# A change to a kernel

A Trainium2 kernel in raw Bass for eight cores. Each change is traced through the code before it is run; then its result is given, and at the end why.

## The inputs

From the reference program:

~~~python
kernel_name = 'mk_decoder_preln_d1_seqx_r2_6950f6'
~~~

The reference program's inputs, by name, type and shape, before any split over the cores:

~~~text
x: float32 [16, 100, 512]
ctx_1024: float32 [16, 722, 512]
L0_attn_qkv_w: float32 [1536, 512]
L0_attn_qkv_b: float32 [1536]
L0_attn_out_w: float32 [512, 512]
L0_attn_out_b: float32 [512]
L0_attn_decay_alpha: float32 [16]
L0_xattn_W_qkv: float32 [512, 1536]
L0_xattn_W_proj: float32 [512, 512]
L0_xattn_b_proj: float32 [512]
L0_ffn_router_w: float32 [16, 512]
L0_ffn_router_b: float32 [16]
L0_ffn_expert_w: float32 [16, 512, 512]
~~~

## The kernel

This version passes the check below. Parts that the changes do not touch are left out, as marked.

~~~python
from contextlib import ExitStack
import concourse.bass as bass
from concourse import mybir
F32 = mybir.dt.float32
F16 = mybir.dt.float16
ALU = mybir.AluOpType
ACT = mybir.ActivationFunctionType
AX = mybir.AxisListType
P = 128
NCORES = 8
B, T, D = 16, 100, 512
LB = B // NCORES
NTK = LB * T
S = 722
H, HD = 16, 32
E = 16
KD = D // P
HB = P // HD
# ... lines 19 to 26 left out
WS = 64.0
SCALE = float(HD) ** -0.5
LN_EPS = 1e-5
EPS = 1e-10
BIG = 3.0e38
PR = 4
PV_LAG = PR - 1
# ... lines 34 to 44 stand in the diff
    return sum(n for _, _, n in PIECES[:piece + 1])
def chunks_of(piece):
    return range(chunks_to(piece) - PIECES[piece][2], chunks_to(piece))
NH = 7
STEPS = [(u, c) for u in range(NU) for c in range(NC)]
# ... lines 50 to 70 stand in the diff
    for _k, _unit in enumerate(_units):
        for _part in range(_parts):
            FILL_AT.setdefault(POINTS[_i + _k * _parts + _part], []).append((_unit, _part, _parts))
for _point, _units in (
        ("tail1", [("E", 4)]), ("tail2", [("X", 1)]), ("tail3", [("E", 5)]), ("tail4", [("T", 1), ("E", 6)]),
        ("tail5", [("R", 1)]), ("tail6", [("G", 1), ("I", 1)])):
# ... lines 77 to 83 left out
FILL = [unit for units in FILL_AT.values() for unit, part, _ in units if part == 0]
FILL_NO = {unit: i for i, unit in enumerate(FILL)}
# ... lines 86 to 93 left out
FULL = list(range(NH, E))
EBANKS = (0, 4, 6, 2)
def decoder_layer(nc, x_in, ctx_in, qkv_w, out_w, xqkv_w, xproj_w, router_w, expert_w, qk_bias, row_bias, decay,
                  ident_in, dist_in, ones_in, y_out):
    gate_dram = nc.dram_tensor("gate_scratch", [LB, E, T], F32, kind="Internal").ap()
    with ExitStack() as stack:
# ... lines 100 to 103 left out
        def at(name, shape, dt):
            n = mybir.dt.size(dt)
            for s in shape[1:]:
                n *= s
            t = nc.alloc_sbuf_tensor_at(name, shape, dt, offset=cursor[0])
            cursor[0] += -(-n // 32) * 32
            assert cursor[0] <= base + room, (name, cursor[0] - base - room)
            return t
# ... lines 112 to 115 left out
        def sem(name):
            return stack.enter_context(nc.semaphore(name))
        ident = at("ident", [P, P], F32)
        rows = at("rows", [T, 3 * D + E], F32)
        vb_row, ob_row, pb_row = (rows[:, i * D:(i + 1) * D] for i in range(3))
        rb_row = rows[:, 3 * D:3 * D + E]
        decay_row = at("decay_row", [T, H], F32)
        qkb_col = at("qkb_col", [P, 2 * KD], F32)
        X = at("X", [T, LB, D], F32)
        xn = ring("xn", LB, [T, D], F32)
        x2e = xn
        nT_hi, nT_lo = pair("nT", [P, KD, NTK])
        attT_hi, attT_lo = pair("attT", [P, KD, NTK])
        qx_hi, qx_lo = pair("qx", [P, KD, NTK])
        router_raw = at("router_raw", [P, KD, E], F32)
        rT_hi, rT_lo = pair("rT", [P, KD, E])
        eps_col = at("eps_col", [P, 1], F32)
        stats, mv = at("stats", [T, LB, 6], F32), at("mv", [T, LB, 2], F32)
# ... lines 134 to 140 stand in the diff
        lg, rep = (at(n, [T, LB, E + 2], F32) for n in ("lg", "rep"))
        top8 = at("top8", [T, LB, 8], F32)
        mask, ex, gate = (at(n, [T, LB, E], F32) for n in ("mask", "ex", "gate"))
        gsum = at("gsum", [T, LB, 8], F32)
        gateT = ring("gateT", LB, [E, T], F32)
        raw = ring("raw", NRAW, [P, KD * D], F32)
        wop_hi, wop_lo = pair("wop", [P, KD, D])
        ew = [None] * ESLOTS
        first = cursor[0]
        wqkv_hi, wqkv_lo = pair("wqkv", [P, 3, KD, D])
# ... lines 151 to 162 left out
        for i, old in enumerate(("wx0", "ctx0", "wx1", "VA0", "wx2")):
            first = cursor[0]
# ... lines 165 to 176 left out
        first = cursor[0]
# ... lines 178 to 184 left out
        first = cursor[0]
# ... lines 186 to 197 left out
        qT, kT = at("qT", [P, KD, NTK], F32), at("kT", [P, KD, NTK], F32)
        probs = ring("probs", LB, [T, HB, KD * T], F32)
        pT = ring("pT", LB, [T, HB, KD * T], F32)
        decay_bias = at("decay_bias", [T, HB, KD * T], F32)
        V1 = ring("V1", LB, [T, D], F32)
        neg_dist = at("neg_dist", [T, T], F32)
        assert cursor[0] <= end
        cursor[0] = end
        psum = stack.enter_context(nc.psum_tensor("psum", [P, BANKS, 512], F32))
# ... lines 207 to 217 stand in the diff
                self.bn, self.var, self.log, self.rec, self.shift, self.xn, self.tr, self.hi, self.lo, self.bias = (
                    sem(f"ln{n}_{s}") for s in ("bn", "var", "log", "rec", "shift", "xn", "tr", "hi", "lo", "bias"))
        ln1, ln2, ln3 = Norm(1), Norm(2), Norm(3)
        ln1_xn1, k_ev, vb_ld = sem("ln1_xn1"), sem("k_ev"), sem("vb_ld")
        qk_mm, qk_ev, v_mm, v_ev = sem("qk_mm"), sem("qk_ev"), sem("v_mm"), sem("v_ev")
        s1_mm, s1_t, s1_max, s1_sub, s1_exp, s1_sum, s1_rec, s1_nrm = (
            sem(f"s1_{n}") for n in ("mm", "t", "max", "sub", "exp", "sum", "rec", "nrm"))
        pT_tr, pT_ev, o1_mm, o1_hi, o1_lo = sem("pT_tr"), sem("pT_ev"), sem("o1_mm"), sem("o1_hi"), sem("o1_lo")
        out_mm, res1, q_mm, q_hi, q_lo = sem("out_mm"), sem("res1"), sem("q_mm"), sem("q_hi"), sem("q_lo")
        fill_mm, fill_hi, fill_free, plain_ev = sem("fill_mm"), sem("fill_hi"), sem("fill_free"), sem("plain_ev")
        ones_ld, qs_ld = sem("ones_ld"), sem("qs_ld")
        ks_ld = [sem(f"ks_ld{p}") for p in range(NU // 2)]
        max_mm, max_rd, max_tr, max_ev = sem("max_mm"), sem("max_rd"), sem("max_tr"), sem("max_ev")
        st_mm, p_exp, p_los, pv_mm = sem("st_mm"), sem("p_exp"), sem("p_los"), sem("pv_mm")
        nrm, att_rd, at_tr, at_hi, at_lo = sem("nrm"), sem("att_rd"), sem("at_tr"), sem("at_hi"), sem("at_lo")
        lg_set, top_dve, lg_exp, x2e_set = (sem(n) for n in ("lg_set", "top_dve", "lg_exp", "x2e_set"))
        gate_out, gate_ld = sem("gate_out"), [[sem(f"gate_ld{b}_{part}") for part in range(2)] for b in range(LB)]
        half_mm, half_mul, plain_mul = sem("half_mm"), sem("half_mul"), sem("plain_mul")
        e_mm, e_mul, e_add, y_st = sem("e_mm"), sem("e_mul"), sem("e_add"), sem("y_st")
        STACK_DMAS = 3
        TOP_STEPS = 16
        def need(eng, s, v):
            if v > 0:
                eng.wait_ge(s, v)
        def filled(eng, unit):
            if unit[0] == "E":
                eng.wait_ge(plain_ev, unit[1] + 1)
            else:
                eng.wait_ge(fill_free, LATER.index(unit) + 1)
        def is_split(eng, piece, kd=None):
# ... lines 248 to 269 left out
        def raw_of(piece):
            n = PIECES[piece][2]
            w = S if n < KD else D
            return raw[piece % NRAW][:, 0:n * w].rearrange("p (k n) -> p k n", k=n)
# ... lines 274 to 309 left out
        def bank(i, n=P, cols=512):
            return psum[0:n, i, 0:cols]
# ... lines 312 to 315 left out
        def fill_bank(unit):
            return FILL_NO[unit] % 2
# ... lines 318 to 320 left out
        ATTEND_BANK, OUT_BANK, LN2_BANK, Q_BANKS, WARM_UP_BANK = 2, 6, 4, (2, 3, 4, 5), 7
# ... lines 322 to 325 left out
        def _(sp):
            def load(piece):
                if piece >= NRAW:
                    is_split(sp, piece - NRAW)
                name, k, n = PIECES[piece]
# ... lines 331 to 344 stand in the diff
            sp.dma_start(qkb_col[:], qk_bias).then_inc(qkb_ld, 16)
            load(2)
            sp.dma_start(vb_row, row_bias[:, 0:D]).then_inc(vb_ld, 16)
            for piece in range(3, PIECE["xqkv", 2] + 1):
                load(piece)
            sp.dma_start(rows[:, D:], row_bias[:, D:]).then_inc(rows_ld, 16)
            sp.dma_start(router_raw[:], router_w).then_inc(router_ld, 16)
            for piece in range(PIECE["wo", 0], PIECE["ctx1", 1] + 1):
                load(piece)
            def stack_queries():
                for r, part in enumerate((qx_hi, qx_lo, qx_hi)):
                    sp.dma_start(QS[HD * r:HD * r + HD, :, :, :], part[:]).then_inc(qs_ld, 16)
            def stack_keys(p):
                filled(sp, ("K", 2 * p + 1, 1))
                if p >= 2:
                    sp.wait_ge(st_mm, (2 * p - 2) * NC)
                two = slice(2 * p % 4, 2 * p % 4 + 2)
                for r, part in enumerate((k_hi, k_hi, k_lo)):
                    sp.dma_start(KS[p % 2][HD * r:HD * r + HD, :, :, :], part[:, two, :]).then_inc(ks_ld[p], 16)
            sp.wait_ge(o1_mm, LB)
            for p in range(2):
                sp.dma_start(KS[p][SROWS:SROWS + 1, :, :, :], ones_in).then_inc(ones_ld, 16)
# ... lines 367 to 401 left out
        def _(pool):
# ... lines 403 to 411 left out
            def add_bias(st, b, bias):
                normalisation(pool, st, b)
                pool.tensor_tensor(X[:, b, :], X[:, b, :], bias, ALU.add).then_inc(st.bias, 1)
# ... lines 415 to 418 left out
            def subtract_max(m):
                pool.wait_ge(s1_max, m + 1)
                with_heads(m, sm_max, ALU.add).then_inc(s1_sub, 1)
            def scale_probs(m):
                pool.wait_ge(s1_rec, m + 1)
                with_heads(m, sm_sum, ALU.mult).then_inc(s1_nrm, 1)
            def split(chunk):
                piece, kd = CHUNKS[chunk]
                if chunk not in ON_POOL:
                    return
                if first_of_engine(chunk):
                    split_place_free(pool, piece)
                pool.wait_ge(split_hi, chunk + 1)
                hi, lo = split_of(piece)
                pool.tensor_tensor(lo[:, kd, :], raw_of(piece)[:, kd, :], hi[:, kd, :],
                                   ALU.subtract).then_inc(split_lo_pool, 1)
            for k in range(2):
                for chunk in chunks_of(PIECE["ctx0", k]):
                    split(chunk)
# ... lines 438 to 451 stand in the diff
            pool.wait_ge(o1_mm, LB)
            pool.memset(VA[1][:, :, :, HD:HD + 1], 1.0).then_inc(pad_set, 1)
            for r in range(PR):
                pool.memset(P_hi[r][:, HB * T:], 0.0).then_inc(pad_set, 1)
                pool.memset(P_lo[r][:, HB * T:], 0.0).then_inc(pad_set, 1)
            for b in range(LB):
                add_bias(ln2, b, pb_row)
            def add_parts(u):
                pool.wait_ge(nrm, 3 * u + 3)
                need(pool, at_tr, u - 1)
                pool.tensor_tensor(att2[u % 2][:], av_hi[:], av_lo[:], ALU.add).then_inc(att_rd, 1)
# ... lines 463 to 474 left out
            def add_expert(i, cols):
# ... lines 476 to 478 left out
                pool.tensor_tensor(a, a, t, ALU.add).then_inc(e_add, 1)
            pool.wait_ge(gate_ld[0][0], 16)
            filled(pool, ("I", 0))
            for e in range(NH):
# ... lines 483 to 485 left out
                pool.tensor_tensor(t, t, g, ALU.mult).then_inc(plain_mul, 1)
                pool.wait_ge(plain_mul, e + 1)
                need(pool, e_add, e)
                pool.tensor_tensor(acc[:, :, tokens(0)], acc[:, :, tokens(0)], t, ALU.add).then_inc(e_add, 1)
# ... lines 490 to 493 left out
            for e in FULL[:-1]:
                pool.wait_ge(e_mul, e - NH + 1)
                add_expert(add_no(e), slice(0, NTK))
        @block.scalar
# ... lines 498 to 506 stand in the diff
                last = act.activation(split_of(piece)[0][:, kd, :], raw_of(piece)[:, kd, :], ACT.Copy,
                                      scale=weight_scale(piece))
                last.then_inc(split_hi, 1)
            def split_piece(name, k=0):
                for chunk in chunks_of(PIECE[name, k]):
                    split(chunk)
            def inverse_std(st, b):
                act.wait_ge(st.var, b + 1)
                act.activation(log_var[:, b:b + 1], mv[:, b, 1:2], ACT.Ln, bias=eps_col[0:T, 0:1]).then_inc(st.log, 1)
                act.wait_ge(st.log, b + 1)
                act.activation(rstd[:, b:b + 1], log_var[:, b:b + 1], ACT.Exp, scale=-0.5).then_inc(st.rec, 1)
            def normalised(st, b):
                act.wait_ge(st.shift, b + 1)
                act.activation(xn[b][:], X[:, b, :], ACT.Identity, bias=shift[:, b:b + 1],
                               scale=rstd[:, b:b + 1]).then_inc(st.xn, 1)
            def turned_hi(st, b, bk):
                act.wait_ge(st.tr, b + 1)
# ... lines 524 to 555 stand in the diff
                act.wait_ge(s1_sub, m + 1)
                act.activation(pr, pr, ACT.Exp).then_inc(s1_exp, 1)
            def turned_probs(m):
                b, hf = m // 2, m % 2
                for j2 in range(2):
                    act.wait_ge(pT_tr, 2 * m + j2 + 1)
                    act.activation(pT[b][:, 2 * hf + j2, :], bank(turn_bank(m, j2), T, KD * T),
                                   ACT.Copy).then_inc(pT_ev, 1)
            def attended_hi(b):
                act.wait_ge(o1_mm, b + 1)
                act.activation(attT_hi[:, :, tokens(b)], blocks(ATTEND_BANK + b, width=T), ACT.Copy).then_inc(o1_hi, 1)
            def evacuate(point):
                for unit in EVACUATE_AT.get(point, []):
                    i, bk = FILL_NO[unit], fill_bank(unit)
                    if unit[0] not in "KVTE":
                        continue
                    act.wait_ge(fill_mm, i + 1)
                    if unit[0] == "E":
                        e = unit[1]
                        need(act, e_add, e - len(plain) + 1)
                        act.wait_ge(st_mm, (NU - 2) * NC)
                        act.activation(plain[e % len(plain)][:], blocks(bk, width=T), ACT.Copy).then_inc(plain_ev, 1)
                        continue
                    if unit[0] == "K":
                        _, u, hf = unit
                        if u >= 4:
                            act.wait_ge(ks_ld[u // 2 - 2], 16 * STACK_DMAS)
                        act.activation(k_hi[:, u % 4, SH * hf:SH * hf + SH], bank(bk, P, SH), ACT.Copy,
                                       scale=1.0 / WS).then_inc(fill_hi, 1)
                    elif unit[0] == "V":
                        _, b, c = unit
                        if c == 0:
                            act.wait_ge(pad_set, 1 if b == 0 else 2)
                        act.activation(VA[b][0:CS[c], c, :, 0:HD], blocks(bk, CS[c], H, HD), ACT.Copy,
                                       scale=1.0 / WS).then_inc(fill_hi, 1)
# ... lines 591 to 630 stand in the diff
                act.activation(QS[SROWS:SROWS + 1, :, f, tokens(b)],
                               psum[SROWS:SROWS + 1, 2, 0:HB * T].rearrange("o (j t) -> o j t", j=HB),
                               ACT.Copy).then_inc(max_ev, 1)
            def attended_again_hi(u):
                b, f = u // KD, u % KD
                act.wait_ge(at_tr, u + 1)
                act.activation(attT_hi[:, f, tokens(b)], psum[:, 6 + u % 2, 300:300 + T], ACT.Copy).then_inc(at_hi, 1)
# ... lines 638 to 643 left out
            for n in range(NSTEP):
# ... lines 645 to 651 left out
                act.activation(P32[r][0:m, :], bank(4 + n % 2, m, HB * T), ACT.Exp, scale=SCALE).then_inc(p_exp, 1)
# ... lines 653 to 673 left out
        def _(dve):
            def split(chunk):
                piece, kd = CHUNKS[chunk]
                if chunk in ON_POOL:
                    return
                if first_of_engine(chunk):
                    split_place_free(dve, piece)
                dve.wait_ge(split_hi, chunk + 1)
                hi, lo = split_of(piece)
                dve.scalar_tensor_tensor(out=lo[:, kd, :], in0=raw_of(piece)[:, kd, :], scalar=weight_scale(piece),
                                         in1=hi[:, kd, :], op0=ALU.mult, op1=ALU.subtract).then_inc(split_lo, 1)
            def split_piece(name, k=0):
                for chunk in chunks_of(PIECE[name, k]):
                    split(chunk)
            def statistics(st, b):
                dve.bn_stats(stats[:, b, :], X[:, b, :]).then_inc(st.bn, 1)
                dve.wait_ge(st.bn, b + 1)
                dve.bn_aggr(mv[:, b, :], stats[:, b, :]).then_inc(st.var, 1)
            def scale_shift(st, b):
                dve.wait_ge(st.rec, b + 1)
                dve.scalar_tensor_tensor(out=shift[:, b:b + 1], in0=mv[:, b, 0:1], scalar=-1.0, in1=rstd[:, b:b + 1],
                                         op0=ALU.mult, op1=ALU.mult).then_inc(st.shift, 1)
            def turned_lo(st, b, bk):
                dve.wait_ge(st.hi, b + 1)
                dve.scalar_tensor_tensor(out=nT_lo[:, :, tokens(b)], in0=blocks(bk, width=T), scalar=1.0,
# ... lines 699 to 713 stand in the diff
            for kd in range(KD // 2, KD):
                split(chunks_of(PIECE["qkv", 0])[kd])
            dve.wait_ge(sp_act, 1)
            dve.tensor_scalar(softplus[:, 1, :], softplus[:, 1, :], 1.0, None, ALU.add).then_inc(sp_dve, 1)
            dve.memset(lg[:], BIG).then_inc(lg_set, 1)
            dve.wait_ge(sp_act, 2)
# ... lines 720 to 735 stand in the diff
                                         op1=ALU.add).then_inc(v_ev, 1)
            def half(hf):
                return slice(hf * H // 2, (hf + 1) * H // 2)
            def by_head(b):
                return probs[b][:].rearrange("q j (f k) -> q (j f) k", f=KD)
            def logits(m):
                b, hf = m // 2, m % 2
                dve.wait_ge(s1_mm, b + 1)
                j, bk = slice(2 * hf, 2 * hf + 2), SCORE_BANK + 2 * hf
                dve.scalar_tensor_tensor(out=probs[b][:, j, :], in0=psum[0:T, bk:bk + 2, 0:KD * T], scalar=SCALE,
                                         in1=decay_bias[:, j, :], op0=ALU.mult, op1=ALU.add).then_inc(s1_t, 1)
# ... lines 747 to 751 left out
            def invert_sums(m):
                b, hf = m // 2, m % 2
                dve.wait_ge(s1_exp, m + 1)
                dve.tensor_reduce(sm_sum[b][:, half(hf)], by_head(b)[:, half(hf), :], AX.X, ALU.add).then_inc(s1_sum, 1)
                dve.wait_ge(s1_sum, m + 1)
                dve.reciprocal(sm_sum[b][:, half(hf)], sm_sum[b][:, half(hf)]).then_inc(s1_rec, 1)
            def attended_lo(b):
                dve.wait_ge(o1_hi, b + 1)
                dve.scalar_tensor_tensor(out=attT_lo[:, :, tokens(b)], in0=blocks(ATTEND_BANK + b, width=T), scalar=1.0,
                                         in1=attT_hi[:, :, tokens(b)], op0=ALU.mult, op1=ALU.subtract).then_inc(o1_lo, 1)
# ... lines 762 to 779 left out
            def evacuate(point):
                for unit in EVACUATE_AT.get(point, []):
# ... lines 782 to 805 left out
                    elif kind == "X":
                        b = unit[1]
                        dve.wait_ge(ln2.bias, b + 1)
                        last = dve.scalar_tensor_tensor(out=X[:, b, :], in0=bank(bk, T), scalar=1.0 / WS,
                                                        in1=X[:, b, :], op0=ALU.mult, op1=ALU.add)
                    elif kind == "R":
                        b = unit[1]
                        dve.wait_ge(rows_ld, 16)
# ... lines 814 to 820 left out
                    last.then_inc(fill_free, 1)
                    if kind == "X":
                        filled(dve, unit)
                        statistics(ln3, unit[1])
# ... lines 825 to 852 stand in the diff
            dve.scalar_tensor_tensor(out=rT_lo[:], in0=router_raw[:], scalar=WS, in1=rT_hi[:], op0=ALU.mult,
                                     op1=ALU.subtract).then_inc(router_split, 1)
            split_piece("xqkv", 0)
# ... lines 856 to 878 stand in the diff
                dve.tensor_reduce(negm[:, h:h + 1], psum[0:T, bk:bk + 2, 0:SH], AX.XY, ALU.max,
                                  negate=True).then_inc(max_rd, 1)
            def normalise(u):
                pv = psum[0:T, 6 + u % 2, 0:HB * VW].rearrange("q (j w) -> q j w", w=VW)
                dve.wait_ge(pv_mm, (u + 1) * NC)
                need(dve, att_rd, u)
                dve.reciprocal(rden[:].unsqueeze(2), pv[:, :, HD:HD + 1]).then_inc(nrm, 1)
                dve.wait_ge(nrm, 3 * u + 1)
                scale = rden[:].unsqueeze(2).to_broadcast([T, HB, HD])
                dve.tensor_tensor(av_hi[:], pv[:, :, 0:HD], scale, ALU.mult).then_inc(nrm, 1)
                dve.tensor_tensor(av_lo[:], pv[:, :, HD + 1:VW], scale, ALU.mult).then_inc(nrm, 1)
            def attended_again_lo(u):
                b, f = u // KD, u % KD
                dve.wait_ge(at_hi, u + 1)
                dve.scalar_tensor_tensor(out=attT_lo[:, f, tokens(b)], in0=psum[:, 6 + u % 2, 300:300 + T], scalar=1.0,
                                         in1=attT_hi[:, f, tokens(b)], op0=ALU.mult, op1=ALU.subtract).then_inc(at_lo, 1)
# ... lines 895 to 973 left out
            for e in FULL:
# ... lines 975 to 977 left out
                if e < E - 1:
                    dve.wait_ge(e_mm, e - NH + 1)
                    src = psum[:, bk:bk + 2, 0:2 * NTK].rearrange("p k (f t) -> p k f t", f=2)
                    multiply(add_no(e), e, src, slice(0, NTK)).then_inc(e_mul, 1)
            for half in range(2):
# ... lines 983 to 988 left out
                src = psum[:, EBANKS[(len(FULL) - 1) % 4] + half, 0:2 * NTK].rearrange("p (f t) -> p f t", f=2)
                dve.tensor_tensor(t, src, g, ALU.mult).then_inc(e_mul, 1)
                dve.wait_ge(e_mul, len(FULL) + half)
                dve.wait_ge(e_add, i)
                dve.tensor_tensor(acc[:, ks, :], acc[:, ks, :], t, ALU.add).then_inc(e_add, 1)
        @block.tensor
        def _(pe):
            def product(dst, stationary, moving, arrive=None, part=0, parts=1):
                n = 0
                for kd in range(KD):
                    if arrive is not None and n * parts // (3 * KD) == part:
                        arrive(kd)
                    for a, b in split3(*stationary(kd), *moving(kd)):
                        if n * parts // (3 * KD) == part:
                            mm = pe.matmul(dst, a, b, start=(n == 0), stop=(n == 3 * KD - 1), skip_group_check=parts > 1)
                        n += 1
                return mm
# ... lines 1006 to 1010 left out
                normalisation(pe, st, b)
                transposes(blocks(bk, width=T), xn[b]).then_inc(st.tr, 1)
            def arriving(name, k=0):
# ... lines 1014 to 1032 stand in the diff
                        arriving("qkv", 2) if b == 0 else None).then_inc(v_mm, 1)
            def scores(b):
                for f in range(KD):
                    for j in range(HB):
                        r = slice(HD * j, HD * j + HD)
# ... lines 1038 to 1077 left out
            def fill(point):
# ... lines 1079 to 1126 left out
            pe.wait_ge(qk_ev, KD)
            pe.wait_ge(k_ev, KD)
            scores(0)
            values(0)
            values(1)
# ... lines 1132 to 1157 stand in the diff
            for f in range(KD):
                w = slice(f * P, f * P + P)
# ... lines 1160 to 1166 stand in the diff
                if j == 0:
                    pe.wait_ge(ks_ld[u // 2], 16 * STACK_DMAS)
                need(pe, max_rd, h if h >= HB else h - HB + 2)
                need(pe, max_ev, u)
                for i in range(2):
                    mm = pe.matmul(bank(max_bank(h) + i, T, SH), QS[0:SROWS, j, f, tokens(b)],
# ... lines 1173 to 1182 stand in the diff
                b, f = u // KD, u % KD
                m, r = CS[c], n % PR
                if n == 0:
                    pe.wait_ge(pad_set, 2 + 2 * PR)
# ... lines 1187 to 1191 left out
                for j in range(HB):
# ... lines 1193 to 1195 left out
                    mm = pe.matmul(psum[:, 6 + u % 2, o:o + HD + 1], P_lo[r][0:m, q], VA[b][0:m, c, h, 0:HD + 1],
                                   start=False, stop=(c == NC - 1), skip_group_check=True)
                mm.then_inc(pv_mm, 1)
            def turn_attended(u):
# ... lines 1200 to 1205 stand in the diff
                fill(f"M{j}")
            turn_max(0)
            fill("M4")
            pe.wait_ge(ones_ld, 32)
            for n in range(NSTEP):
# ... lines 1211 to 1221 left out
                    scores_for_max((u + 1) * HB + c)
                if c == 5 and u > 0:
                    turn_attended(u - 1)
                if n >= PV_LAG:
# ... lines 1226 to 1233 stand in the diff
                weighted_values(n)
# ... lines 1235 to 1244 stand in the diff
                    pe.wait_ge(half_mul, HALF_BANKS.index(bk) + 1)
                is_split(pe, PIECE["expert", e])
                expert(e, lambda nb: psum[:, bk, nb * T:nb * T + T], tokens(1)).then_inc(half_mm, 1)
            for i, e in enumerate(FULL):
# ... lines 1249 to 1254 left out
                else:
                    pe.wait_ge(half_mul, max(k + 1 for k, bank in enumerate(HALF_BANKS) if bank in (bk, bk + 1)))
# ... lines 1257 to 1259 left out
def kernel(x, ctx_1024, L0_attn_qkv_w, L0_attn_qkv_b, L0_attn_out_w, L0_attn_out_b, L0_attn_decay_alpha,
# ... lines 1261 to 1266 left out
    def by_rows(w, parts=1):
# ... lines 1268 to 1300 left out
    parts = [got.results[c]["y"].reshape(P, KD, LB, T).transpose(2, 3, 1, 0).reshape(LB, T, D) for c in range(NCORES)]
    return np.concatenate(parts, axis=0)
~~~

## The check

Each version is built for the chip and then run in the instruction-level simulator with its race detector on. The run must end, and the outputs must be finite and agree with the reference within bounds. A version can fail by a data race, a semaphore race, a deadlock, NaN or inf, wrong values, a read of memory that it has not written, or a refusal by the build. The simulator fills memory that was never written with NaN and refuses most reads of bytes that still belong to an earlier tile.

## Change 1, to the kernel above

~~~diff
--- before.py
+++ after.py
@@ -34,11 +34,13 @@
 NRAW = 4
 ESLOTS = 7
 BANKS = 8
-WARM_UP = 20
-IDLE_PRODUCTS = 3
+WARM_UP = 15
+WARM_BETWEEN = 3
+IDLE_PRODUCTS = 5
 PIECES = [("qkv", 0, KD), ("qkv", 1, KD), ("qkv", 2, KD), ("ctx0", 0, KD // 2), ("ctx0", 1, KD // 2), ("xqkv", 1, KD),
           ("xqkv", 2, KD), ("wo", 0, KD), ("xqkv", 0, KD), ("ctx1", 0, KD // 2), ("ctx1", 1, KD // 2), ("wp", 0, KD)]
 PIECES += [("expert", e, KD) for e in range(E)]
+HALVED = [("qkv", 0), ("qkv", 1), ("qkv", 2), ("xqkv", 1)]
 CHUNKS = [(i, kd) for i, (_, _, n) in enumerate(PIECES) for kd in range(n)]
 PIECE = {(name, k): i for i, (name, k, _) in enumerate(PIECES)}
 def chunks_to(piece):
@@ -50,21 +52,23 @@
 STD_AT, NORM_AT, TURN_AT, ROUTE_AT = (5, 2), (5, 3), (5, 4), (6, 0)
 def after(step, n):
     return STEPS[STEPS.index(step) + n]
-IDLE_AT = ((5, 1), (5, 2), (5, 3))
+IDLE_AT = {(5, 1): ("T", 0), (5, 2): ("T", 0), (5, 3): ("T", 0), (5, 5): ("R", 0)}
+IDLE_TAIL = {"tail4": (("T", 1), 10), "tail6": (("G", 1), 8)}
 POINTS = [f"M{j}" for j in range(HB + 1)] + STEPS
 DEALT = [
-    ("M0", 2, [("K", 4, 0), ("K", 4, 1)]),
-    ("M4", 1, [("K", 5, 0)]),
-    ((0, 0), 2, [("K", 5, 1), ("V", 1, 0), ("K", 6, 0), ("K", 6, 1), ("K", 7, 0), ("K", 7, 1)]),
+    ("M0", 2, [("K", 5, 0), ("K", 5, 1)]),
+    ("M4", 1, [("V", 1, 0)]),
+    ((0, 0), 3, [("K", 6, 0), ("K", 6, 1), ("K", 7, 0), ("K", 7, 1)]),
     ((2, 0), 3, [("V", 1, 1), ("V", 1, 2), ("V", 1, 3), ("V", 1, 4), ("V", 1, 5)]), ((4, 3), KD, [("X", 0)]),
     (TURN_AT, 1, [("T", 0)]), (ROUTE_AT, 1, [("R", 0)]), ((6, 1), 2, [("E", 0), ("E", 1), ("E", 2)]),
     ((7, 1), 1, [("G", 0), ("I", 0)]), ((7, 3), 2, [("E", 3)]),
 ]
 FILL_AT = {}
 for _point, _units in (
-        ("F1", [("K", 0, 0), ("K", 0, 1)]), ("F2", [("K", 1, 0)]), ("F3", [("K", 1, 1)]), ("F4", [("V", 0, 0)]),
-        ("F5", [("V", 0, 1)]), ("F6", [("V", 0, 2)]), ("F7", [("V", 0, 3)]), ("F8", [("V", 0, 4), ("K", 2, 0)]),
-        ("F9", [("K", 2, 1)]), ("F10", [("K", 3, 0), ("K", 3, 1), ("V", 0, 5)])):
+        ("F1", [("K", 0, 0)]), ("F2", [("K", 0, 1)]), ("F3", [("K", 1, 0)]), ("F4", [("K", 1, 1)]), ("F5", [("K", 2, 0)]),
+        ("F6", [("K", 2, 1)]), ("F7", [("V", 0, 0)]), ("F8", [("V", 0, 1)]), ("F9", [("V", 0, 2)]), ("F10", [("V", 0, 3)]),
+        ("F11", [("V", 0, 4), ("K", 3, 0)]), ("F12", [("K", 3, 1)]),
+        ("F13", [("V", 0, 5), ("K", 4, 0), ("K", 4, 1)])):
     FILL_AT[_point] = [(unit, 0, 1) for unit in _units]
 for _first, _parts, _units in DEALT:
     _i = POINTS.index(_first)
@@ -134,7 +138,8 @@
         log_var, rstd, shift = (at(n, [T, LB], F32) for n in ("log_var", "rstd", "shift"))
         softplus = at("softplus", [T, 3, H], F32)
         sm_max, sm_sum = ring("sm_max", LB, [T, H], F32), ring("sm_sum", LB, [T, H], F32)
-        negm = at("negm", [T, LB * H], F32)
+        negm = at("negm", [T, LB * H], F16)
+        ident16 = at("ident16", [T, T], F16)
         att2 = ring("att2", 2, [T, HB, HD], F32)
         av_hi, av_lo = at("av_hi", [T, HB, HD], F32), at("av_lo", [T, HB, HD], F32)
         rden = at("rden", [T, HB], F32)
@@ -207,11 +212,11 @@
         x_ld, ident_ld, rows_ld, qkb_ld, dist_ld, router_ld = (
             sem(f"{n}_ld") for n in ("x", "ident", "rows", "qkb", "dist", "router"))
         decay_ld = sem("decay_ld")
-        first_ld = sem("first_ld")
+        half_ld = {PIECE[piece]: sem("half_ld_{}{}".format(*piece)) for piece in HALVED}
         raw_ld = [sem(f"raw_ld{i}") for i in range(NRAW)]
         split_hi, split_lo, split_lo_pool, router_split = (
             sem(n) for n in ("split_hi", "split_lo", "split_lo_pool", "router_split"))
-        zeros_set, eps_set, pad_set = (sem(f"{n}_set") for n in ("zeros", "eps", "pad"))
+        zeros_set, eps_set, pad_set, ident_set = (sem(f"{n}_set") for n in ("zeros", "eps", "pad", "ident"))
         sp_dve, sp_act, decay_set = sem("sp_dve"), sem("sp_act"), sem("decay_set")
         class Norm:
             def __init__(self, n):
@@ -331,14 +336,19 @@
                 src = {"qkv": qkv_w, "xqkv": xqkv_w, "expert": expert_w, "wo": out_w, "wp": xproj_w,
                        "ctx0": ctx_in[0], "ctx1": ctx_in[1]}[name]
                 src = src[k] if name in ("qkv", "xqkv", "expert") else src
+                if piece in half_ld:
+                    half = slice(0, KD // 2)
+                    sp.dma_start(raw_of(piece)[:, half, :], src[:, half, :]).then_inc(half_ld[piece], 16)
+                    half = slice(KD // 2, KD)
+                    sp.dma_start(raw_of(piece)[:, half, :], src[:, half, :]).then_inc(raw_ld[piece % NRAW], 16)
+                    return
                 if name.startswith("ctx"):
                     src = src[:, k * n:(k + 1) * n, :]
                 sp.dma_start(raw_of(piece), src).then_inc(raw_ld[piece % NRAW], 16)
-            sp.dma_start(X[:], x_in).then_inc(x_ld, 16)
-            first, halves = raw_of(0), (slice(0, KD // 2), slice(KD // 2, KD))
-            sp.dma_start(first[:, halves[0], :], qkv_w[0][:, halves[0], :]).then_inc(first_ld, 16)
+            for b in range(LB):
+                sp.dma_start(X[:, b, :], x_in[:, b, :]).then_inc(x_ld, 16)
             sp.dma_start(ident[:], ident_in).then_inc(ident_ld, 16)
-            sp.dma_start(first[:, halves[1], :], qkv_w[0][:, halves[1], :]).then_inc(raw_ld[0], 16)
+            load(0)
             sp.dma_start(decay_row[:], decay).then_inc(decay_ld, 16)
             sp.dma_start(neg_dist[:], dist_in).then_inc(dist_ld, 16)
             load(1)
@@ -438,14 +448,14 @@
             subtract_max(0)
             subtract_max(1)
             scale_probs(0)
+            scale_probs(1)
             subtract_max(2)
-            scale_probs(1)
             subtract_max(3)
-            scale_probs(2)
             pool.wait_ge(rows_ld, 16)
             add_bias(ln1, 0, ob_row)
+            scale_probs(2)
+            add_bias(ln1, 1, ob_row)
             scale_probs(3)
-            add_bias(ln1, 1, ob_row)
             for k in range(2):
                 for chunk in chunks_of(PIECE["ctx1", k]):
                     split(chunk)
@@ -498,9 +508,9 @@
         def _(act):
             def split(chunk):
                 piece, kd = CHUNKS[chunk]
-                if chunk == 0:
-                    act.wait_ge(first_ld, 16)
-                elif kd == 0 or chunk == KD // 2:
+                if kd == 0 and piece in half_ld:
+                    act.wait_ge(half_ld[piece], 16)
+                elif kd == 0 or kd == KD // 2 and piece in half_ld:
                     act.wait_ge(raw_ld[piece % NRAW], 16 * (piece // NRAW + 1))
                 if kd == 0:
                     split_place_free(act, piece)
@@ -524,32 +534,40 @@
                 act.activation(nT_hi[:, :, tokens(b)], blocks(bk, width=T), ACT.Copy).then_inc(st.hi, 1)
             act.preload_act_table_set("natural_log_exp_and_others")
             act.wait_ge(eps_set, 1)
-            for b in range(LB):
-                inverse_std(ln1, b)
+            def split_half(name, k, half):
+                for chunk in chunks_of(PIECE[name, k])[half * KD // 2:(half + 1) * KD // 2]:
+                    split(chunk)
+            inverse_std(ln1, 0)
             normalised(ln1, 0)
-            for kd in range(KD // 2):
-                split(chunks_of(PIECE["qkv", 0])[kd])
-            for b in range(LB):
-                turned_hi(ln1, b, 2 + b)
-            for kd in range(KD // 2, KD):
-                split(chunks_of(PIECE["qkv", 0])[kd])
+            inverse_std(ln1, 1)
+            turned_hi(ln1, 0, 2)
+            split_half("qkv", 0, 0)
+            turned_hi(ln1, 1, 3)
+            split_half("qkv", 0, 1)
             act.wait_ge(sp_dve, 1)
             act.activation(softplus[:, 1, :], softplus[:, 0, :], ACT.Exp).then_inc(sp_act, 1)
+            split_half("qkv", 1, 0)
             act.wait_ge(sp_dve, 2)
             act.activation(softplus[:, 2, :], softplus[:, 1, :], ACT.Ln).then_inc(sp_act, 1)
-            split_piece("qkv", 1)
+            split_half("qkv", 1, 1)
             def qk_out(i):
                 act.wait_ge(qk_mm, i + 1)
                 src = psum[:, 4 + i % 4, 0:NTK]
-                act.activation(qT[:, i, :], src, ACT.Identity, bias=qkb_col[:, i:i + 1],
-                               scale=1.0 / WS).then_inc(qk_ev, 1)
+                turned, done = (qT, qk_ev) if i < KD else (kT, k_ev)
+                act.activation(turned[:, i % KD, :], src, ACT.Identity, bias=qkb_col[:, i:i + 1],
+                               scale=1.0 / WS).then_inc(done, 1)
             act.wait_ge(qkb_ld, 16)
             qk_out(0)
             qk_out(1)
-            split_piece("qkv", 2)
+            split_half("qkv", 2, 0)
             qk_out(2)
             qk_out(3)
+            split_half("qkv", 2, 1)
+            qk_out(4)
+            qk_out(5)
             split_piece("ctx0", 0)
+            qk_out(6)
+            qk_out(7)
             split_piece("ctx0", 1)
             def exponentials(m):
                 pr = probs[m // 2][:, m % 2 * HB // 2:(m % 2 + 1) * HB // 2, :]
@@ -591,40 +609,45 @@
                     else:
                         act.activation(nT_hi[:, :, tokens(unit[1])], blocks(bk, width=T), ACT.Copy).then_inc(fill_hi, 1)
             split_piece("xqkv", 1)
+            split_piece("xqkv", 2)
+            evacuate("F1")
             exponentials(0)
-            split_piece("xqkv", 2)
+            evacuate("F2")
             exponentials(1)
-            evacuate("F1")
+            evacuate("F3")
             turned_probs(0)
+            evacuate("F4")
+            turned_probs(1)
             exponentials(2)
-            evacuate("F2")
-            turned_probs(1)
+            evacuate("F5")
+            split_piece("wo")
             exponentials(3)
-            evacuate("F3")
+            evacuate("F6")
             attended_hi(0)
-            evacuate("F4")
+            evacuate("F7")
             turned_probs(2)
-            split_piece("wo")
-            evacuate("F5")
+            split_piece("xqkv", 0)
+            evacuate("F8")
             turned_probs(3)
-            split_piece("xqkv", 0)
-            evacuate("F6")
+            split_piece("ctx1", 0)
+            evacuate("F9")
+            split_piece("ctx1", 1)
             attended_hi(1)
-            split_piece("ctx1", 0)
-            evacuate("F7")
+            evacuate("F10")
             for b in range(LB):
                 inverse_std(ln2, b)
             for b in range(LB):
                 normalised(ln2, b)
-            evacuate("F8")
+            evacuate("F11")
             for b in range(LB):
                 turned_hi(ln2, b, LN2_BANK + b)
-            split_piece("ctx1", 1)
-            evacuate("F9")
+            evacuate("F12")
             for f in range(KD):
                 act.wait_ge(q_mm, f + 1)
                 act.activation(qx_hi[:, f, :], bank(Q_BANKS[f], P, NTK), ACT.Copy, scale=1.0 / WS).then_inc(q_hi, 1)
-            evacuate("F10")
+            evacuate("F13")
+            act.wait_ge(ident_ld, 16)
+            act.activation(ident16[:], ident[0:T, 0:T], ACT.Copy).then_inc(ident_set, 1)
             def max_out(u):
                 b, f = u // KD, u % KD
                 act.wait_ge(max_tr, u + 1)
@@ -699,15 +722,15 @@
                                          in1=nT_hi[:, :, tokens(b)], op0=ALU.mult, op1=ALU.subtract).then_inc(st.lo, 1)
             dve.memset(qx_hi[:], 0.0).then_inc(zeros_set, 1)
             dve.wait_ge(x_ld, 16)
-            for b in range(LB):
-                statistics(ln1, b)
+            statistics(ln1, 0)
             scale_shift(ln1, 0)
+            dve.wait_ge(x_ld, 32)
+            statistics(ln1, 1)
             dve.wait_ge(ln1.rec, 2)
             dve.tensor_scalar(xn[1][:], X[:, 1, :], mv[:, 1, 0:1], rstd[:, 1:2], ALU.subtract, ALU.mult).then_inc(ln1_xn1, 1)
-            for kd in range(KD // 2):
-                split(chunks_of(PIECE["qkv", 0])[kd])
             for b in range(LB):
                 turned_lo(ln1, b, 2 + b)
+                split(chunks_of(PIECE["qkv", 0])[b])
             dve.wait_ge(decay_ld, 16)
             dve.scalar_tensor_tensor(out=softplus[:, 0, :], in0=decay_row[:], scalar=-1.0, in1=decay_row[:], op0=ALU.mult,
                                      op1=ALU.min).then_inc(sp_dve, 1)
@@ -720,16 +743,7 @@
             dve.scalar_tensor_tensor(out=softplus[:, 0, :], in0=decay_row[:], scalar=0.0, in1=softplus[:, 2, :],
                                      op0=ALU.max, op1=ALU.add).then_inc(sp_dve, 1)
             split_piece("qkv", 1)
-            dve.wait_ge(qkb_ld, 16)
-            def keys_out(i):
-                dve.wait_ge(qk_mm, i + 1)
-                dve.tensor_scalar(kT[:, i - KD, :], psum[:, 4 + i % 4, 0:NTK], 1.0 / WS, qkb_col[:, i:i + 1], ALU.mult,
-                                  ALU.add).then_inc(k_ev, 1)
-            for kd in range(KD):
-                split(chunks_of(PIECE["qkv", 2])[kd])
-                if kd % 2 == 1:
-                    keys_out(KD + kd - 1)
-                    keys_out(KD + kd)
+            split_piece("qkv", 2)
             def v_out(b):
                 dve.wait_ge(v_mm, b + 1)
                 dve.scalar_tensor_tensor(out=V1[b][:], in0=bank(VALUE_BANK + b, T), scalar=1.0 / WS, in1=vb_row, op0=ALU.mult,
@@ -825,28 +839,31 @@
             dve.wait_ge(decay_set, HB)
             logits(0)
             logits(1)
+            split_piece("xqkv", 1)
             largest(0)
             largest(1)
+            logits(2)
+            logits(3)
+            evacuate("F1")
             dve.wait_ge(vb_ld, 16)
             v_out(0)
-            split_piece("xqkv", 1)
+            evacuate("F2")
             v_out(1)
-            logits(2)
-            logits(3)
             invert_sums(0)
+            evacuate("F3")
+            invert_sums(1)
             largest(2)
-            invert_sums(1)
+            evacuate("F4")
             largest(3)
-            evacuate("F1")
             split_piece("xqkv", 2)
-            evacuate("F2")
+            evacuate("F5")
             invert_sums(2)
-            evacuate("F3")
+            evacuate("F6")
+            attended_lo(0)
             invert_sums(3)
-            attended_lo(0)
-            evacuate("F4")
             split_piece("wo")
-            evacuate("F5")
+            evacuate("F7")
+            evacuate("F8")
             dve.wait_ge(router_ld, 16)
             dve.tensor_scalar(rT_hi[:], router_raw[:], WS, None, ALU.mult).then_inc(router_split, 1)
             dve.wait_ge(router_split, 1)
@@ -856,23 +873,23 @@
             dve.wait_ge(out_mm, 1)
             residual(0, bank(OUT_BANK, T), ln1.bias, res1)
             statistics(ln2, 0)
-            evacuate("F6")
+            evacuate("F9")
             attended_lo(1)
-            evacuate("F7")
+            evacuate("F10")
             dve.wait_ge(out_mm, 2)
             residual(1, bank(OUT_BANK + 1, T), ln1.bias, res1)
             statistics(ln2, 1)
             for b in range(LB):
                 scale_shift(ln2, b)
-            evacuate("F8")
+            evacuate("F11")
             for b in range(LB):
                 turned_lo(ln2, b, LN2_BANK + b)
-            evacuate("F9")
+            evacuate("F12")
             for f in range(KD):
                 dve.wait_ge(q_hi, f + 1)
                 dve.scalar_tensor_tensor(out=qx_lo[:, f, :], in0=bank(Q_BANKS[f], P, NTK), scalar=1.0 / WS,
                                          in1=qx_hi[:, f, :], op0=ALU.mult, op1=ALU.subtract).then_inc(q_lo, 1)
-            evacuate("F10")
+            evacuate("F13")
             def maximum(h):
                 dve.wait_ge(max_mm, h + 1)
                 bk = max_bank(h)
@@ -1014,19 +1031,26 @@
                 return lambda kd: is_split(pe, PIECE[name, k], kd)
             def keep_warm(bk, operand, n):
                 for _ in range(n):
-                    pe.matmul(bank(bk, P, 2 * NTK), operand[:, 0, 0:P], operand[:, 0:2, :], start=True, stop=True)
+                    pe.matmul(bank(bk, P, 2 * NTK), operand[:, 0, 0:P], operand[:, 0:2, 0:NTK], start=True, stop=True)
             pe.wait_ge(zeros_set, 1)
             keep_warm(WARM_UP_BANK, qx_hi, WARM_UP)
             pe.wait_ge(ident_ld, 16)
             for b in range(LB):
                 turn_tokens(ln1, b, 2 + b)
+                keep_warm(WARM_UP_BANK, qx_hi, WARM_BETWEEN)
             pe.wait_ge(ln1.lo, LB)
-            for i in range(2 * KD):
-                need(pe, qk_ev, min(i - 3, KD))
+            def rows_of(i, part=0, parts=1):
                 w, f = i // KD, slice(i % KD * P, i % KD * P + P)
-                product(psum[:, 4 + i % 4, 0:NTK], lambda kd: (wqkv_hi[:, w, kd, f], wqkv_lo[:, w, kd, f]),
-                        lambda kd: (nT_hi[:, kd, :], nT_lo[:, kd, :]),
-                        arriving("qkv", w) if i % KD == 0 else None).then_inc(qk_mm, 1)
+                return product(psum[:, 4 + i % 4, 0:NTK], lambda kd: (wqkv_hi[:, w, kd, f], wqkv_lo[:, w, kd, f]),
+                               lambda kd: (nT_hi[:, kd, :], nT_lo[:, kd, :]),
+                               arriving("qkv", w) if i % KD == 0 else None, part, parts)
+            for i in range(KD):
+                rows_of(i, 0, 2)
+            for i in range(KD):
+                rows_of(i, 1, 2).then_inc(qk_mm, 1)
+            for i in range(KD, 2 * KD):
+                pe.wait_ge(qk_ev, i - KD + 1)
+                rows_of(i).then_inc(qk_mm, 1)
             def values(b):
                 product(bank(VALUE_BANK + b, T), lambda kd: (nT_hi[:, kd, tokens(b)], nT_lo[:, kd, tokens(b)]),
                         lambda kd: (wqkv_hi[:, 2, kd, :], wqkv_lo[:, 2, kd, :]),
@@ -1132,26 +1156,29 @@
             pe.wait_ge(s1_t, 2)
             scores(1)
             fill("F1")
+            fill("F2")
+            fill("F3")
             pe.wait_ge(v_ev, LB)
             turn_probs(0)
-            fill("F2")
+            fill("F4")
             turn_probs(1)
-            fill("F3")
+            fill("F5")
+            fill("F6")
             attend(0)
-            fill("F4")
+            fill("F7")
             turn_probs(2)
-            fill("F5")
+            fill("F8")
             turn_probs(3)
             project_out(0)
-            fill("F6")
+            fill("F9")
             attend(1)
-            fill("F7")
+            fill("F10")
             project_out(1)
-            fill("F8")
+            fill("F11")
             pe.wait_ge(pT_ev, 8)
             for b in range(LB):
                 turn_tokens(ln2, b, LN2_BANK + b)
-            fill("F9")
+            fill("F12")
             pe.wait_ge(ln2.lo, LB)
             pe.wait_ge(o1_lo, LB)
             pe.wait_ge(res1, LB)
@@ -1160,7 +1187,7 @@
                 product(bank(Q_BANKS[f], P, NTK), lambda kd: (wx[0][0][:, kd, w], wx[0][1][:, kd, w]),
                         lambda kd: (nT_hi[:, kd, :], nT_lo[:, kd, :]),
                         arriving("xqkv", 0) if f == 0 else None).then_inc(q_mm, 1)
-            fill("F10")
+            fill("F13")
             def scores_for_max(h):
                 u = h // HB
                 b, f, j = u // KD, u % KD, h % HB
@@ -1173,10 +1200,12 @@
                                    KS[u // 2 % 2][0:SROWS, j, u % 2, SH * i:SH * i + SH], start=True, stop=True)
                 mm.then_inc(max_mm, 1)
             def turn_max(u):
+                if u == 0:
+                    pe.wait_ge(ident_set, 1)
                 pe.wait_ge(max_rd, (u + 1) * HB)
                 for j in range(HB):
                     mm = pe.matmul(psum[SROWS:SROWS + 1, 2, j * T:j * T + T], negm[:, u * HB + j:u * HB + j + 1],
-                                   ident[0:T, 0:T], start=True, stop=True)
+                                   ident16[:], start=True, stop=True)
                 mm.then_inc(max_tr, 1)
             def weighted_values(n):
                 u, c = n // NC, n % NC
@@ -1200,6 +1229,9 @@
                 pe.wait_ge(att_rd, u + 1)
                 pe.transpose(psum[:, 6 + u % 2, 300:300 + T], att2[u % 2][:].rearrange("q j d -> q (j d)"),
                              ident[0:T, 0:T]).then_inc(at_tr, 1)
+            def warm_until(unit, n):
+                filled(pe, FILL[FILL_NO[unit] - 2])
+                keep_warm(fill_bank(unit), wop_hi, n)
             pe.wait_ge(qs_ld, 16 * STACK_DMAS)
             for j in range(HB):
                 scores_for_max(j)
@@ -1226,8 +1258,7 @@
                     weighted_values(n - PV_LAG)
                 fill((u, c))
                 if (u, c) in IDLE_AT:
-                    filled(pe, FILL[FILL_NO["T", 0] - 2])
-                    keep_warm(fill_bank(("T", 0)), nT_hi, IDLE_PRODUCTS)
+                    warm_until(IDLE_AT[u, c], IDLE_PRODUCTS)
                 if c == HB - 1 and u + 1 < NU:
                     turn_max(u + 1)
             for n in range(NSTEP - PV_LAG, NSTEP):
@@ -1235,10 +1266,13 @@
             fill("tail1")
             turn_attended(NU - 1)
             for i in range(2, 6):
+                if f"tail{i}" in IDLE_TAIL:
+                    warm_until(*IDLE_TAIL[f"tail{i}"])
                 fill(f"tail{i}")
             pe.wait_ge(at_lo, NU)
             for e in range(NH):
                 if e == 2:
+                    warm_until(*IDLE_TAIL["tail6"])
                     fill("tail6")
                 bk = HALF_BANKS[e]
                 if bk in HALF_BANKS[:e]:
~~~

### Trace

1. The diff, in order.
- Constants: `WARM_UP` 15, `WARM_BETWEEN` 3, `IDLE_PRODUCTS` 5, `HALVED` with four pieces.
- `IDLE_AT`, `IDLE_TAIL`, `DEALT`, F1 to F13: fill units are dealt to new points.
- `negm` becomes F16; `ident16` [T, T] F16 is new.
- Semaphores: `first_ld` goes; four `half_ld` and `ident_set` come.
- SP: halved loads, and `X` in two DMAs, both on `x_ld`.
- Pool: softmax and bias steps are reordered.
- ACT: per-half splits, `kT` evacuated here, new fill order, `ident16` written.
- DVE: `x_ld` waited at 16 and 32, `keys_out` removed, new order.
- PE: Q rows in two parts over banks 4 to 7, new fill order, F16 max turn, warm-up products on `wop_hi`.

2. Halved loads. `half_ld[piece]` gets one increment of 16 from one DMA. The second half goes to `raw_ld[piece % NRAW]`. ACT waits on `half_ld` at kd 0 and on `raw_ld` at kd 2, with value `16 * (piece // NRAW + 1)`. For piece 0 that is 16 on slot 0; for xqkv 1 (piece 5) it is 32 on slot 1. Is slot 1's second DMA in flight with its first? `load` calls `is_split(sp, piece - NRAW)` first, so piece 1 has been split before piece 5 starts. Each wait names one DMA, and this closes.

3. `X` loads. SP runs `for b in range(LB): sp.dma_start(X[:, b, :], x_in[:, b, :]).then_inc(x_ld, 16)`. With LB = 2 there are two DMAs back to back and no wait between them. DVE does `dve.wait_ge(x_ld, 16)`, then `statistics(ln1, 0)`, whose `bn_stats` reads `X[:, 0, :]`. Can 16 be met other than by DMA 0? The Trainium skill's DMA page says that the engines of a DMA finish independently and each adds 1 to the semaphore, and that a wait can pass early when the next in-flight DMA on the same semaphore fills the count.

4. With numbers: `X[:, b, :]` has T = 100 partitions, so by the page's rule the largest divisor up to 16 is k = 10. On the SP queue the sequencer writes the other 6 increments at once. DMA 0 issued gives 6; DMA 1 issued gives 12. Four engine completions from either DMA then reach 16, while up to ten shares of `X[:, 0, :]` may still be outstanding. The wait at 16 does not prove that batch 0 has landed. Does same-queue order help? The same page says completion is not FIFO per issuing engine, so it does not.

5. Does another wait cover batch 0? `dve.memset(qx_hi[:], 0.0)` in front of the wait carries no DMA dependency. `inverse_std(ln1, 0)` follows `st.var`, which follows `bn_stats` itself. `dve.wait_ge(x_ld, 32)` comes only after `statistics(ln1, 0)` and `scale_shift(ln1, 0)`. The removed code had one DMA over `X[:]` and one wait at 16, which was exact. The defect stands: different increments can meet the first wait.

6. First phase order. ACT runs `inverse_std(ln1, 0)`, `normalised`, `inverse_std(ln1, 1)`. DVE gives `shift` 1 before it waits for `x_ld` 32, so ACT goes on. DVE then does `turned_lo(ln1, 0, 2)` and split of chunk 0; ACT has done `turned_hi` 0 and chunks 0 and 1. `turned_lo` 1 follows ACT's `turned_hi` 1. `sp_dve` 1 is raised before DVE's chunks 2 and 3, and ACT waits for it after giving their high parts. No cycle appears.

7. Q and K rows. Part 0 of 2 takes n = 0 to 5 (kd 0 and 1), part 1 takes n = 6 to 11. Rows 0 to 3 open one group in each of banks 4 to 7. Could one group's start clear another's written-bits? Each has its own bank, and a start clears only its own bank. Row 4 reuses bank 4 after `qk_ev` 1, row 7 bank 7 after `qk_ev` 4; `qk_out(0)` to `qk_out(3)` raise those. `qk_out(4)` to `qk_out(7)` write `kT[:, i % KD, :]` and raise `k_ev` to 4, which PE awaits before `scores(0)`. `qkb_ld` is awaited on ACT, so the bias read moved with its wait.

8. Softmax order. Pool now needs `s1_rec` 2 before `subtract_max(2)`. DVE does `invert_sums(1)` before `largest(2)`, and ACT gives `exponentials(1)` before F3, so 2 arrives. ACT's `exponentials(2)` needs `s1_sub` 3, which needs `largest(2)`, placed before DVE's F4. PE issues F1 to F3 before waiting for `v_ev` 2; DVE places `v_out(0)` after F1 and `v_out(1)` after F2. No circular wait shows. `split_place_free` is among the left-out lines, so its part is not judged.

9. Fill units. `("K", 4, 0)` at F13 rewrites `k_hi` slot 0 after `ks_ld[0]` reaches 48; `stack_keys(0)` needs K 1, filled at F4. The (0, 0) deal covers 4 × 3 = 12 points, up to (1, 5), and the next starts at (2, 0). Parts tile without overlap.

10. Warm products. `warm_until(("T", 0), 5)` waits for the unit two places back, X 0, then writes T 0's bank before T 0 does. For R 0 the unit is X 0 as well if the counting is loose; the order X 0, T 0, R 0 puts X 0 two before R 0, and T 0's is V(1, 5). Correction: for T 0 the unit is V(1, 5), not X 0. For T 1 it is X 1, and for G 1 it is E 6. Each shares parity with its successor, so the bank has been read. `wop_hi` at step (5, 1) has already been read by PE for X 0. The moving operand is 2 × 200 = 400 columns, inside one bank.

11. The F16 turn. `negm` (stationary) and `ident16` (moving) are both F16, with fp32 output in PSUM. `ident16` is written by ACT after `ident_ld`, and PE waits for `ident_set` before unit 0. `negm` reads follow `max_rd`. The reduction is a maximum, not a sum. SBUF changes by +224 − 64 = 160 bytes; the total cannot be formed.

12. Ranking. The partial wait on `x_ld` is the one fault found; it sits at the kernel's start, on every schedule, since nothing separates the two loads. The stale read of `X[:, 0, :]` would be its consequence. Forecast: the race detector refuses the wait at 16 because increments of both `X` loads can satisfy it.

Verdict before the run: it fails with a semaphore race (chance of passing: 8 in 100).

### Result

The version failed with a semaphore race.

~~~text
SemaphoreRace: DVE (I-1120) waits for semaphore $100 x_ld >= 16, which can be met by SP (I-166) (incremented it to 16) and also by SP (I-167) (incremented it to 32): on hardware the wait may pass after either.
~~~

## Trying a fix

Steps 3 to 5 of the trace found this fault. DVE (I-1120) is `dve.wait_ge(x_ld, 16)`; SP (I-166) and SP (I-167) are the two `X` loads, taking `x_ld` to 16 and 32. Each load needs its own semaphore, so that each wait names one DMA.

~~~diff
--- before.py
+++ after.py
@@ -212,5 +212,5 @@
         x_ld, ident_ld, rows_ld, qkb_ld, dist_ld, router_ld = (
             sem(f"{n}_ld") for n in ("x", "ident", "rows", "qkb", "dist", "router"))
-        decay_ld = sem("decay_ld")
+        decay_ld, x1_ld = sem("decay_ld"), sem("x1_ld")
         half_ld = {PIECE[piece]: sem("half_ld_{}{}".format(*piece)) for piece in HALVED}
         raw_ld = [sem(f"raw_ld{i}") for i in range(NRAW)]
@@ -346,6 +346,6 @@
                     src = src[:, k * n:(k + 1) * n, :]
                 sp.dma_start(raw_of(piece), src).then_inc(raw_ld[piece % NRAW], 16)
-            for b in range(LB):
-                sp.dma_start(X[:, b, :], x_in[:, b, :]).then_inc(x_ld, 16)
+            for b, loaded in enumerate((x_ld, x1_ld)):
+                sp.dma_start(X[:, b, :], x_in[:, b, :]).then_inc(loaded, 16)
             sp.dma_start(ident[:], ident_in).then_inc(ident_ld, 16)
             load(0)
@@ -725,5 +725,5 @@
             statistics(ln1, 0)
             scale_shift(ln1, 0)
-            dve.wait_ge(x_ld, 32)
+            dve.wait_ge(x1_ld, 16)
             statistics(ln1, 1)
             dve.wait_ge(ln1.rec, 2)
~~~

Each load now raises one semaphore from 0 to 16, and DVE waits for the full 16 before it reads that batch. Loads stay split, so batch 0 can still start first. The printed multi-load waits on `ones_ld`, `qs_ld` and `ks_ld` ask for full totals and need no change. One more semaphore is taken; the printed ones number about 120, so the limit is likely kept. The remaining risk is a second fault in the reordered fills or left-out lines, hidden so far. Chance of passing: 83 in 100.

The patched version passed the check.

The run confirms that a semaphore per load clears the race and that no second fault stood behind it in the simulator; the patched version was not run on a chip. The patch cures the fault and gives up no overlap: the loads stay split and DVE waits once for each batch, at the price of one more semaphore. Merging the loads again would also be exact, but would take back that part of the change.

## Why change 1 failed

The rule is in the message and in the Trainium skill's DMA page: with two DMAs in flight on one semaphore, a wait for less than the total of both does not say which of them has finished. Before the change one DMA loaded all of `X[:]`, so 16 was its full count and the wait was exact.

By that page a chip could be harmed too: `bn_stats` could read parts of `X[:, 0, :]` that have not landed. That was not run.

The trace in hindsight. The forecast was right. Steps 3 to 5 decided it; steps 3 and 5 hold, and so does step 4's conclusion, but not its count of outstanding shares.

False: step 4 says that "up to ten shares" of `X[:, 0, :]` may be outstanding when the wait passes. By that page both loads run on the same ten engines, and an engine's increment lands only after all its earlier writes. An increment from DMA 1 therefore means that the same engine's share of DMA 0 has landed and been counted. The four missing increments need at least two engines past DMA 0, so at most eight shares are outstanding. The wait is still too weak.

Also false: step 10 first says `warm_until(("T", 0), 5)` waits for "the unit two places back, X 0". The order V(1, 5), X 0, T 0, R 0 makes it V(1, 5), as the same step then corrects.

Step 2 rests on the left-out body of `is_split`, and step 10's claim that PE has read `wop_hi` for X 0 rests on left-out `fill` code. Step 8 sets `split_place_free` aside.

The patched version keeps every other edit of the change and passed, so for the simulator the doubts of steps 2 and 6 to 11 are settled.

To carry over. When one DMA load is divided into several that increment the same semaphore, check whether any wait for less than the total can be met by a later load still in flight; a semaphore per load makes the wait exact.
